# A change to a kernel

A Trainium2 kernel in Tile. Each change is traced through the code before it is run; then its result is given, and at the end why.

## The kernel

This version passes the check below.

~~~python
from contextlib import ExitStack
import concourse.bass as bass
import concourse.tile as tile
from concourse import mybir
from concourse.masks import make_identity
from concourse._compat import with_exitstack
F32 = mybir.dt.float32
AF = mybir.ActivationFunctionType
ALU = mybir.AluOpType
AX = mybir.AxisListType
P = 128
EPS = 1e-5
class Pipeline:
    def __init__(self):
        self.now = 0
        self.waiting = []
    def later(self, steps, fn):
        self.waiting.append((self.now + steps, fn))
    def step(self, fn):
        fn()
        self.now += 1
        self._run()
    def _run(self):
        due = [w for w in self.waiting if w[0] <= self.now]
        self.waiting = [w for w in self.waiting if w[0] > self.now]
        for _, fn in due:
            fn()
    def drain(self):
        while self.waiting:
            self.now += 1
            self._run()
@with_exitstack
def tile_transformer_block(ctx: ExitStack, tc: tile.TileContext, a: dict, out: bass.AP):
    nc = tc.nc
    x, cond = a["x"], a["ctx_768"]
    w = {k[len("L0_xattn_"):]: v for k, v in a.items() if k.startswith("L0_xattn_")}
    B, S, D = x.shape
    T, DC = cond.shape[1:]
    DA = w["sa_wq"].shape[1]
    DF = w["ff_w2"].shape[0]
    DH = 64
    NPAIR = DA // (2 * DH)
    NT = S // P
    GT = 4
    NG = NT // GT
    NC = D // P
    CC = DC // 2
    KP = T // 2
    QB = 256
    NQ = QB // P
    HB = 512
    NF = DF // P
    scale = DH ** -0.5
    const = ctx.enter_context(tc.tile_pool(name="const", bufs=1))
    wpool = ctx.enter_context(tc.tile_pool(name="w", bufs=6))
    p2 = ctx.enter_context(tc.tile_pool(name="p2", bufs=2))
    p4 = ctx.enter_context(tc.tile_pool(name="p4", bufs=4))
    small = ctx.enter_context(tc.tile_pool(name="small", bufs=4))
    ps_s = ctx.enter_context(tc.tile_pool(name="ps_s", bufs=2, space=bass.MemoryType.PSUM))
    ps_m = ctx.enter_context(tc.tile_pool(name="ps_m", bufs=2, space=bass.MemoryType.PSUM))
    ps_o = ctx.enter_context(tc.tile_pool(name="ps_o", bufs=2, space=bass.MemoryType.PSUM))
    def mm_tile(name):
        return ps_m.tile([P, HB], F32, tag="mm", name=name)
    def out_tile(name):
        return ps_o.tile([P, HB], F32, tag="po", name=name)
    flip = [0]
    def evacuate(dst, src):
        flip[0] ^= 1
        if flip[0]:
            nc.scalar.copy(dst, src)
        else:
            nc.vector.tensor_copy(dst, src)
    xt = {}
    for b in range(B):
        for g in range(NG):
            t = const.tile([P, GT, D], F32, tag=f"x{b}{g}", name=f"x{b}{g}")
            nc.sync.dma_start(
                out=t, in_=x[b, g * GT * P:(g + 1) * GT * P, :].rearrange("(t p) d -> p t d", p=P)
            )
            xt[b, g] = t
    names = ["ln1_g", "ln1_b", "ln2_g", "ln2_b", "ln3_g", "ln3_b", "ff_b1"]
    n_rows = sum(w[n].shape[0] // P for n in names)
    rows = const.tile([n_rows, P], F32, tag="rows", name="rows")
    row_of, r = {}, 0
    for n in names:
        k = w[n].shape[0] // P
        nc.scalar.dma_start(out=rows[r:r + k, :], in_=w[n].rearrange("(r p) -> r p", p=P))
        row_of[n] = r
        r += k
    bias = {}
    for n in ("sa_bo", "ca_bo", "ff_b2"):
        t = const.tile([P, D], F32, tag=n, name=n)
        nc.scalar.dma_start(out=t, in_=w[n].partition_broadcast(P))
        bias[n] = t
    def load_w(name, src, p):
        c = src.shape[0] // p
        t = wpool.tile([p, c, src.shape[1]], F32, tag="w", name=name)
        nc.sync.dma_start(out=t, in_=src.rearrange("(c p) f -> p c f", p=p))
        return t
    ws = {n: load_w(n, w[n], P) for n in ("sa_wq", "sa_wk", "sa_wv", "sa_wo")}
    ws["ca_wk"] = load_w("ca_wk", w["ca_wk"], CC)
    ws["ca_wv"] = load_w("ca_wv", w["ca_wv"], CC)
    ident = const.tile([P, P], F32, tag="ident", name="ident")
    make_identity(nc, ident)
    eps = const.tile([P, 1], F32, tag="eps", name="eps")
    nc.gpsimd.memset(eps, EPS)
    cols = const.tile([P, n_rows], F32, tag="cols", name="cols")
    pt = mm_tile("p_rows")
    nc.tensor.transpose(pt[:, :n_rows], rows, ident[:n_rows, :n_rows])
    nc.vector.tensor_copy(cols, pt[:, :n_rows])
    def layer_norm(b, ln, bo):
        g0, b0 = row_of[ln + "_g"], row_of[ln + "_b"]
        mv = small.tile([P, NT, 2], F32, tag="mv", name=f"mv_{ln}_{b}")
        for t in range(NT):
            st = small.tile([P, 6], F32, tag="st", name=f"st_{ln}_{b}_{t}")
            nc.vector.bn_stats(st, xt[b, t // GT][:, t % GT, :])
            nc.vector.bn_aggr(mv[:, t, :], st)
        std = small.tile([P, NT], F32, tag="std", name=f"std_{ln}_{b}")
        nc.scalar.activation(std, mv[:, :, 1], AF.Sqrt, bias=eps)
        rstd = small.tile([P, NT], F32, tag="rstd", name=f"rstd_{ln}_{b}")
        nc.vector.reciprocal(rstd, std)
        hT = p2.tile([P, NC, S], F32, tag="hT", name=f"hT_{ln}_{b}")
        for g in range(NG):
            xg = xt[b, g]
            xn = p2.tile([P, GT, D], F32, tag="xn", name=f"xn_{ln}_{b}_{g}")
            for i in range(GT):
                t = g * GT + i
                nc.vector.tensor_scalar(
                    xn[:, i, :], xg[:, i, :], mv[:, t, 0:1], rstd[:, t:t + 1],
                    op0=ALU.subtract, op1=ALU.mult,
                )
            nc.gpsimd.tensor_tensor(
                xg, xg, bias[bo].unsqueeze(1).to_broadcast([P, GT, D]), ALU.add
            )
            for c in range(NC):
                ph = mm_tile(f"ph_{ln}_{b}_{g}_{c}")
                for i in range(GT):
                    nc.tensor.transpose(
                        ph[:, i * P:(i + 1) * P], xn[:, i, c * P:(c + 1) * P], ident
                    )
                nc.vector.tensor_scalar(
                    hT[:, c, g * GT * P:(g + 1) * GT * P], ph,
                    cols[:, g0 + c:g0 + c + 1], cols[:, b0 + c:b0 + c + 1],
                    op0=ALU.mult, op1=ALU.add,
                )
        return hT
    ctxT = const.tile([CC, 2, B * T], F32, tag="ctxT", name="ctxT")
    def load_context():
        for b in range(B):
            cn = p2.tile([KP, 2, DC], F32, tag="xn", name=f"cn{b}")
            nc.scalar.dma_start(out=cn, in_=cond[b].rearrange("(t p) d -> p t d", p=KP))
            for c in range(2):
                pc = mm_tile(f"pc{b}{c}")
                for t in range(2):
                    nc.tensor.transpose(
                        pc[:CC, t * KP:(t + 1) * KP], cn[:, t, c * CC:(c + 1) * CC],
                        ident[:KP, :KP],
                    )
                evacuate(ctxT[:, c, b * T:(b + 1) * T], pc[:CC, :T])
    hT, vs, qk, oT = {}, {}, {}, {}
    def project_q(kind, b, pr, wq):
        q = p2.tile([P, S], F32, tag="QT", name=f"q_{kind}{b}_{pr}")
        h = hT[kind, b]
        for n in range(S // HB):
            pq = mm_tile(f"pq_{kind}{b}_{pr}_{n}")
            for c in range(NC):
                nc.tensor.matmul(
                    pq, lhsT=wq[:, c, pr * P:(pr + 1) * P], rhs=h[:, c, n * HB:(n + 1) * HB],
                    start=(c == 0), stop=(c == NC - 1),
                )
            nc.vector.tensor_scalar_mul(q[:, n * HB:(n + 1) * HB], pq, scale)
        return q
    def project_self(b, pr):
        h = hT["sa", b]
        q = project_q("sa", b, pr, ws["sa_wq"])
        k = p2.tile([P, S], F32, tag="KT", name=f"k_sa{b}_{pr}")
        for n in range(S // HB):
            pk = mm_tile(f"pk_sa{b}_{pr}_{n}")
            for c in range(NC):
                nc.tensor.matmul(
                    pk, lhsT=ws["sa_wk"][:, c, pr * P:(pr + 1) * P],
                    rhs=h[:, c, n * HB:(n + 1) * HB], start=(c == 0), stop=(c == NC - 1),
                )
            evacuate(k[:, n * HB:(n + 1) * HB], pk)
        if pr % 2 == 0:
            v = p2.tile([P, NT, 2 * P], F32, tag="V", name=f"v_sa{b}_{pr}")
            for t in range(0, NT, 2):
                pv = mm_tile(f"pv_sa{b}_{pr}_{t}")
                for i in range(2):
                    for c in range(NC):
                        nc.tensor.matmul(
                            pv[:, i * 2 * P:(i + 1) * 2 * P],
                            lhsT=h[:, c, (t + i) * P:(t + i + 1) * P],
                            rhs=ws["sa_wv"][:, c, pr * P:(pr + 2) * P],
                            start=(c == 0), stop=(c == NC - 1),
                        )
                evacuate(v[:, t:t + 2, :].rearrange("p t d -> p (t d)"), pv)
            vs["sa", b] = v
        qk["sa", b, pr] = (q, k, vs["sa", b], (pr % 2) * P)
    def project_cross(b, pr):
        q = project_q("ca", b, pr, ws["ca_wq"])
        k = p2.tile([P, T], F32, tag="KT", name=f"k_ca{b}_{pr}")
        pk = mm_tile(f"pk_ca{b}_{pr}")
        for c in range(2):
            nc.tensor.matmul(
                pk[:, :T], lhsT=ws["ca_wk"][:, c, pr * P:(pr + 1) * P],
                rhs=ctxT[:, c, b * T:(b + 1) * T], start=(c == 0), stop=(c == 1),
            )
        evacuate(k, pk[:, :T])
        if pr == 0:
            v = p2.tile([KP, 2, DA], F32, tag="V", name=f"v_ca{b}")
            for t in range(2):
                for n in range(DA // HB):
                    pv = mm_tile(f"pv_ca{b}_{t}_{n}")
                    for c in range(2):
                        nc.tensor.matmul(
                            pv[:KP, :],
                            lhsT=ctxT[:, c, b * T + t * KP:b * T + (t + 1) * KP],
                            rhs=ws["ca_wv"][:, c, n * HB:(n + 1) * HB],
                            start=(c == 0), stop=(c == 1),
                        )
                    evacuate(v[:, t, n * HB:(n + 1) * HB], pv[:KP, :])
            vs["ca", b] = v
        qk["ca", b, pr] = (q, k, vs["ca", b], pr * P)
    def softmax(u, q, k, t, n_keys):
        sc = [ps_s.tile([P, 2 * HB], F32, tag="s", name=f"s_{u}_{j}") for j in range(2)]
        for n in range(0, n_keys, HB):
            e = min(n + HB, n_keys)
            for j in range(2):
                r = slice(j * DH, (j + 1) * DH)
                nc.tensor.matmul(
                    sc[j][:, n:e], lhsT=q[r, t * P:(t + 1) * P], rhs=k[r, n:e],
                    start=True, stop=True,
                )
        probs = []
        for j in range(2):
            s = sc[j][:, :n_keys]
            neg = small.tile([P, 1], F32, tag="neg", name=f"neg_{u}_{j}")
            nc.vector.tensor_reduce(neg, s, AX.X, ALU.max, negate=True)
            pr = p4.tile([P, n_keys], F32, tag="P", name=f"p_{u}_{j}")
            den = small.tile([P, 1], F32, tag="den", name=f"den_{u}_{j}")
            nc.scalar.activation(pr, s, AF.Exp, bias=neg, accum_out=den)
            rden = small.tile([P, 1], F32, tag="rden", name=f"rden_{u}_{j}")
            nc.vector.reciprocal(rden, den)
            nc.gpsimd.tensor_scalar(pr, pr, rden, 1.0, op0=ALU.mult, op1=ALU.mult)
            probs.append(pr)
        return probs
    def transpose_probs(u, probs, pT, t, kp, nk):
        for i0 in range(0, 2 * nk, GT):
            pp = mm_tile(f"pp_{u}_{i0}")
            for i in range(GT):
                j, kt = divmod(i0 + i, nk)
                nc.tensor.transpose(
                    pp[:kp, i * P:(i + 1) * P], probs[j][:, kt * kp:(kt + 1) * kp], ident
                )
            evacuate(
                pT[:, i0:i0 + GT, t * P:(t + 1) * P],
                pp[:kp, :].rearrange("p (i q) -> p i q", i=GT),
            )
    def weigh_values(u, pT, v, v0, nk, dst):
        po = out_tile(f"po_{u}")
        for kt in range(nk):
            for j in range(2):
                nc.tensor.matmul(
                    po[j * DH:(j + 1) * DH, :QB],
                    lhsT=v[:, kt, v0 + j * DH:v0 + (j + 1) * DH],
                    rhs=pT[:, j * nk + kt, :],
                    start=(kt == 0), stop=(kt == nk - 1),
                )
        evacuate(dst, po[:, :QB])
    def project_out(kind, b, g):
        o, wo = oT[kind, b, g], ws[kind + "_wo"]
        for i in range(GT):
            py = out_tile(f"py_{kind}{b}_{g}_{i}")
            for pr in range(NPAIR):
                nc.tensor.matmul(
                    py[:, :D], lhsT=o[:, pr, i * P:(i + 1) * P], rhs=wo[:, pr, :],
                    start=(pr == 0), stop=(pr == NPAIR - 1),
                )
            xs = xt[b, g][:, i, :]
            nc.vector.tensor_tensor(xs, py[:, :D], xs, ALU.add)
    pipe = Pipeline()
    project = {"sa": project_self, "ca": project_cross}
    def norm_for(kind, b):
        ln, bo = {"sa": ("ln1", "sa_bo"), "ca": ("ln2", "ca_bo"), "ff": ("ln3", "ff_b2")}[kind]
        hT[kind, b] = layer_norm(b, ln, bo)
    def attend(kind, b, pr, meanwhile):
        q, k, v, v0 = qk.pop((kind, b, pr))
        n_keys, kp, nk = (S, P, NT) if kind == "sa" else (T, KP, 2)
        if pr == 0:
            for g in range(NG):
                oT[kind, b, g] = p2.tile([P, NPAIR, GT * P], F32, tag="oT", name=f"o_{kind}{b}_{g}")
        n_blocks = S // QB
        for blk in range(n_blocks):
            pT = p2.tile([kp, 2 * nk, QB], F32, tag="pT", name=f"pT_{kind}{b}_{pr}_{blk}")
            if blk == n_blocks - 1 and meanwhile:
                meanwhile()
            for i in range(NQ):
                t = blk * NQ + i
                u = f"{kind}{b}_{pr}_{t}"
                def step(u=u, t=t, i=i, pT=pT, blk=blk):
                    probs = softmax(u, q, k, t, n_keys)
                    pipe.later(2, lambda: transpose_probs(u, probs, pT, i, kp, nk))
                    if i == NQ - 1:
                        g, c = divmod(blk * QB, GT * P)
                        dst = oT[kind, b, g][:, pr, c:c + QB]
                        pipe.later(3, lambda: weigh_values(u, pT, v, v0, nk, dst))
                pipe.step(step)
    def finish(kind, b, then):
        for g in range(NG):
            project_out(kind, b, g)
        norm_for(then, b)
    norm_for("sa", 0)
    project["sa"](0, 0)
    def early():
        norm_for("sa", 1)
        load_context()
    pipe.later(4, early)
    jobs = [(kind, b, pr) for kind in ("sa", "ca") for b in range(B) for pr in range(NPAIR)]
    for n, (kind, b, pr) in enumerate(jobs):
        nxt = jobs[n + 1] if n + 1 < len(jobs) else None
        attend(kind, b, pr, (lambda nxt=nxt: project[nxt[0]](*nxt[1:])) if nxt else None)
        if (kind, b, pr) == ("sa", B - 1, NPAIR - 2):
            ws["ca_wq"] = load_w("ca_wq", w["ca_wq"], P)
            ws["ca_wo"] = load_w("ca_wo", w["ca_wo"], P)
        if pr == NPAIR - 1:
            pipe.later(
                3, lambda kind=kind, b=b: finish(kind, b, "ca" if kind == "sa" else "ff")
            )
        if (kind, b, pr) == ("ca", 0, 0):
            w1 = [load_w(f"ff_w1_{c}", w["ff_w1"][c * P:(c + 1) * P, :], P) for c in range(NC)]
            w2 = load_w("ff_w2", w["ff_w2"], P)
    pipe.drain()
    b1 = row_of["ff_b1"]
    for b in range(B):
        h = hT["ff", b]
        for g in range(NG):
            uT = p2.tile([P, NF, GT * P], F32, tag="oT", name=f"u{b}_{g}")
            tok = slice(g * GT * P, (g + 1) * GT * P)
            for f in range(NF):
                pa = ps_s.tile([P, 2, HB], F32, tag="s", name=f"pa{b}_{g}_{f}")
                for half in (1, 0):
                    for c in range(NC):
                        nc.tensor.matmul(
                            pa[:, half, :],
                            lhsT=w1[c][:, 0, half * DF + f * P:half * DF + (f + 1) * P],
                            rhs=h[:, c, tok], start=(c == 0), stop=(c == NC - 1),
                        )
                gate = p4.tile([P, HB], F32, tag="P", name=f"gate{b}_{g}_{f}")
                nc.scalar.activation(
                    gate, pa[:, 1, :], AF.Gelu, bias=cols[:, b1 + NF + f:b1 + NF + f + 1]
                )
                nc.vector.scalar_tensor_tensor(
                    uT[:, f, :], pa[:, 0, :], cols[:, b1 + f:b1 + f + 1], gate,
                    op0=ALU.add, op1=ALU.mult,
                )
            for i in range(GT):
                py = out_tile(f"pf{b}_{g}_{i}")
                for f in range(NF):
                    nc.tensor.matmul(
                        py[:, :D], lhsT=uT[:, f, i * P:(i + 1) * P], rhs=w2[:, f, :],
                        start=(f == 0), stop=(f == NF - 1),
                    )
                xs = xt[b, g][:, i, :]
                nc.vector.tensor_tensor(xs, py[:, :D], xs, ALU.add)
            nc.sync.dma_start(
                out=out[b, tok, :].rearrange("(t p) d -> p t d", p=P), in_=xt[b, g]
            )
_INS = [
    "x", "ctx_768",
    "L0_xattn_ln1_g", "L0_xattn_ln1_b", "L0_xattn_ln2_g", "L0_xattn_ln2_b",
    "L0_xattn_ln3_g", "L0_xattn_ln3_b",
    "L0_xattn_sa_wq", "L0_xattn_sa_wk", "L0_xattn_sa_wv", "L0_xattn_sa_wo", "L0_xattn_sa_bo",
    "L0_xattn_ca_wq", "L0_xattn_ca_wk", "L0_xattn_ca_wv", "L0_xattn_ca_wo", "L0_xattn_ca_bo",
    "L0_xattn_ff_w1", "L0_xattn_ff_b1", "L0_xattn_ff_w2", "L0_xattn_ff_b2",
]
def kernel(**inputs):
    import numpy as _np
    import concourse.bacc as _bacc
    from concourse.bass_utils import run_bass_kernel_spmd as _run
    nc = _bacc.Bacc("TRN2", target_bir_lowering=False, num_devices=1)
    arrays, args = {}, {}
    for name in _INS:
        v = _np.ascontiguousarray(inputs[name])
        arrays[f"in_{name}_dram"] = v
        args[name] = nc.dram_tensor(
            f"in_{name}_dram", v.shape, mybir.dt.from_np(v.dtype), kind="ExternalInput"
        ).ap()
    shape = arrays["in_x_dram"].shape
    out = nc.dram_tensor("out_0_dram", shape, F32, kind="ExternalOutput").ap()
    with tile.TileContext(nc) as tc:
        tile_transformer_block(tc, args, out)
    r = _run(nc, [arrays], core_ids=[0])
    return r.results[0]["out_0_dram"]
~~~

## The check

Each version is built for the chip and then run in the instruction-level simulator with its race detector on. The run must end, and the outputs must be finite and agree with the reference within bounds. A version can fail by a data race, a semaphore race, a deadlock, NaN or inf, wrong values, a read of memory that it has not written, or a refusal by the build. The simulator fills memory that was never written with NaN and refuses most reads of bytes that still belong to an earlier tile. Tile gives a tile its slot at its first write; tiles of one tag take their slots in the order in which the code first writes them, while other ready work may be reordered; a deadlock over slots is found when the kernel is built.

## Change 1, to the kernel above

~~~diff
--- before.py
+++ after.py
@@ -46,9 +46,13 @@
     NC = D // P
     CC = DC // 2
     KP = T // 2
+    KB = 32
+    NB = -(-T // KB)
+    VC = 2 * P
     QB = 256
     NQ = QB // P
     HB = 512
+    TG = HB // T
     NF = DF // P
     scale = DH ** -0.5
     const = ctx.enter_context(tc.tile_pool(name="const", bufs=1))
@@ -57,12 +61,11 @@
     p4 = ctx.enter_context(tc.tile_pool(name="p4", bufs=4))
     small = ctx.enter_context(tc.tile_pool(name="small", bufs=4))
     ps_s = ctx.enter_context(tc.tile_pool(name="ps_s", bufs=2, space=bass.MemoryType.PSUM))
-    ps_m = ctx.enter_context(tc.tile_pool(name="ps_m", bufs=2, space=bass.MemoryType.PSUM))
-    ps_o = ctx.enter_context(tc.tile_pool(name="ps_o", bufs=2, space=bass.MemoryType.PSUM))
+    ps_m = ctx.enter_context(tc.tile_pool(name="ps_m", bufs=4, space=bass.MemoryType.PSUM))
     def mm_tile(name):
         return ps_m.tile([P, HB], F32, tag="mm", name=name)
     def out_tile(name):
-        return ps_o.tile([P, HB], F32, tag="po", name=name)
+        return ps_m.tile([P, HB], F32, tag="mm", name=name)
     flip = [0]
     def evacuate(dst, src):
         flip[0] ^= 1
@@ -197,6 +200,27 @@
                 evacuate(v[:, t:t + 2, :].rearrange("p t d -> p (t d)"), pv)
             vs["sa", b] = v
         qk["sa", b, pr] = (q, k, vs["sa", b], (pr % 2) * P)
+    def project_values(b, n):
+        v = p2.tile([P, NB, VC], F32, tag="V", name=f"v_ca{b}_{n}")
+        nc.gpsimd.memset(v[:, NB - 1, :], 0.0)
+        for t in range(0, T, P):
+            m = min(P, T - t)
+            vn = p2.tile([P, VC], F32, tag="xn", name=f"vn{b}_{n}_{t}")
+            pv = mm_tile(f"pv_ca{b}_{t}_{n}")
+            for c in range(2):
+                nc.tensor.matmul(
+                    pv[:m, :VC], lhsT=ctxT[:, c, b * T + t:b * T + t + m],
+                    rhs=ws["ca_wv"][:, c, n * VC:(n + 1) * VC],
+                    start=(c == 0), stop=(c == 1),
+                )
+            evacuate(vn[:m, :], pv[:m, :VC])
+            for k in range(0, m, KB):
+                r = min(KB, m - k)
+                for a4 in range(P // KB):
+                    nc.sync.dma_start(
+                        out=v[a4 * KB:a4 * KB + r, (t + k) // KB, :], in_=vn[k:k + r, :]
+                    )
+        return v
     def project_cross(b, pr):
         q = project_q("ca", b, pr, ws["ca_wq"])
         k = p2.tile([P, T], F32, tag="KT", name=f"k_ca{b}_{pr}")
@@ -207,21 +231,9 @@
                 rhs=ctxT[:, c, b * T:(b + 1) * T], start=(c == 0), stop=(c == 1),
             )
         evacuate(k, pk[:, :T])
-        if pr == 0:
-            v = p2.tile([KP, 2, DA], F32, tag="V", name=f"v_ca{b}")
-            for t in range(2):
-                for n in range(DA // HB):
-                    pv = mm_tile(f"pv_ca{b}_{t}_{n}")
-                    for c in range(2):
-                        nc.tensor.matmul(
-                            pv[:KP, :],
-                            lhsT=ctxT[:, c, b * T + t * KP:b * T + (t + 1) * KP],
-                            rhs=ws["ca_wv"][:, c, n * HB:(n + 1) * HB],
-                            start=(c == 0), stop=(c == 1),
-                        )
-                    evacuate(v[:, t, n * HB:(n + 1) * HB], pv[:KP, :])
-            vs["ca", b] = v
-        qk["ca", b, pr] = (q, k, vs["ca", b], pr * P)
+        if pr % 2 == 0:
+            vs["ca", b] = project_values(b, pr // 2)
+        qk["ca", b, pr] = (q, k, vs["ca", b], pr % 2 * P)
     def softmax(u, q, k, t, n_keys):
         sc = [ps_s.tile([P, 2 * HB], F32, tag="s", name=f"s_{u}_{j}") for j in range(2)]
         for n in range(0, n_keys, HB):
@@ -268,6 +280,62 @@
                     start=(kt == 0), stop=(kt == nk - 1),
                 )
         evacuate(dst, po[:, :QB])
+    def cross_softmax(u, q, k, t0, nt):
+        sc = ps_s.tile([P, 2, HB], F32, tag="s", name=f"sc_{u}")
+        for i in range(nt):
+            for j in range(2):
+                r = slice(j * DH, (j + 1) * DH)
+                nc.tensor.matmul(
+                    sc[:, j, i * T:(i + 1) * T], lhsT=q[r, (t0 + i) * P:(t0 + i + 1) * P],
+                    rhs=k[r, :], start=True, stop=True,
+                )
+        neg = small.tile([P, 2, TG], F32, tag="neg", name=f"neg_{u}")
+        nc.vector.tensor_reduce(
+            neg[:, :, :nt], sc[:, :, :nt * T].rearrange("p j (i k) -> p j i k", k=T), AX.X, ALU.max,
+            negate=True,
+        )
+        pr = p4.tile([P, 2, TG, NB * KB], F32, tag="P", name=f"p_{u}")
+        nc.gpsimd.memset(pr[:, :, :, T:], 0.0)
+        den = small.tile([P, 2, TG], F32, tag="den", name=f"den_{u}")
+        for j in range(2):
+            for i in range(nt):
+                nc.scalar.activation(
+                    pr[:, j, i, :T], sc[:, j, i * T:(i + 1) * T], AF.Exp,
+                    bias=neg[:, j, i:i + 1], accum_out=den[:, j, i:i + 1],
+                )
+        rden = small.tile([P, 2, TG], F32, tag="rden", name=f"rden_{u}")
+        nc.vector.reciprocal(rden[:, :, :nt], den[:, :, :nt])
+        for j in range(2):
+            for i in range(nt):
+                nc.gpsimd.tensor_scalar(
+                    pr[:, j, i, :T], pr[:, j, i, :T], rden[:, j, i:i + 1], 1.0,
+                    op0=ALU.mult, op1=ALU.mult,
+                )
+        return pr
+    def cross_transpose(pr, pT, t0, nt):
+        for j in range(2):
+            nc.vector.transpose(
+                pT[:, j, :, t0 * KB:(t0 + nt) * KB].rearrange("p n (i q) -> p i n q", q=KB),
+                pr[:, j, :nt, :].rearrange("p i (n k) -> p i n k", k=KB),
+            )
+    def cross_values(u, pT, v, v0, dst):
+        po = [out_tile(f"po_{u}_{a4}") for a4 in range(P // KB)]
+        for n in range(NB):
+            for a4 in range(P // KB):
+                r = slice(a4 * KB, (a4 + 1) * KB)
+                for j in range(2):
+                    nc.tensor.matmul(
+                        po[a4][j * DH:(j + 1) * DH, :NT * KB],
+                        lhsT=v[r, n, v0 + j * DH:v0 + (j + 1) * DH], rhs=pT[r, j, n, :],
+                        start=(n == 0), stop=(n == NB - 1),
+                        tile_position=(a4 * KB, j * DH),
+                    )
+        for a4 in range(P // KB):
+            for g in range(NG):
+                evacuate(
+                    dst[g].rearrange("p (t a q) -> p t a q", a=P // KB, q=KB)[:, :, a4, :],
+                    po[a4][:, g * GT * KB:(g + 1) * GT * KB].rearrange("p (t q) -> p t q", q=KB),
+                )
     def project_out(kind, b, g):
         o, wo = oT[kind, b, g], ws[kind + "_wo"]
         for i in range(GT):
@@ -306,6 +374,24 @@
                         dst = oT[kind, b, g][:, pr, c:c + QB]
                         pipe.later(3, lambda: weigh_values(u, pT, v, v0, nk, dst))
                 pipe.step(step)
+    def attend_cross(b, pr, meanwhile):
+        q, k, v, v0 = qk.pop(("ca", b, pr))
+        if pr == 0:
+            for g in range(NG):
+                oT["ca", b, g] = p2.tile([P, NPAIR, GT * P], F32, tag="oT", name=f"o_ca{b}_{g}")
+        pT = p2.tile([P, 2, NB, NT * KB], F32, tag="pT", name=f"pT_ca{b}_{pr}")
+        groups = [(t, min(TG, NT - t)) for t in range(0, NT, TG)]
+        for n, (t0, nt) in enumerate(groups):
+            u = f"ca{b}_{pr}_{t0}"
+            if n == len(groups) - 1 and meanwhile:
+                meanwhile()
+            def step(u=u, t0=t0, nt=nt, last=(n == len(groups) - 1)):
+                probs = cross_softmax(u, q, k, t0, nt)
+                pipe.later(1, lambda: cross_transpose(probs, pT, t0, nt))
+                if last:
+                    dst = [oT["ca", b, g][:, pr, :] for g in range(NG)]
+                    pipe.later(2, lambda: cross_values(u, pT, v, v0, dst))
+            pipe.step(step)
     def finish(kind, b, then):
         for g in range(NG):
             project_out(kind, b, g)
@@ -319,7 +405,11 @@
     jobs = [(kind, b, pr) for kind in ("sa", "ca") for b in range(B) for pr in range(NPAIR)]
     for n, (kind, b, pr) in enumerate(jobs):
         nxt = jobs[n + 1] if n + 1 < len(jobs) else None
-        attend(kind, b, pr, (lambda nxt=nxt: project[nxt[0]](*nxt[1:])) if nxt else None)
+        ahead = (lambda nxt=nxt: project[nxt[0]](*nxt[1:])) if nxt else None
+        if kind == "sa":
+            attend(kind, b, pr, ahead)
+        else:
+            attend_cross(b, pr, ahead)
         if (kind, b, pr) == ("sa", B - 1, NPAIR - 2):
             ws["ca_wq"] = load_w("ca_wq", w["ca_wq"], P)
             ws["ca_wo"] = load_w("ca_wo", w["ca_wo"], P)
~~~

### Trace

1. Inventory, in diff order.
 - Constants `KB=32`, `NB`, `VC=256`, `TG=HB // T`.
 - PSUM: `ps_o` goes and `ps_m` has 4 bufs, so `out_tile` shares tag `mm`.
 - `project_values`: tags `V`, `xn`, `mm`, one Pool memset, DMAs on sync.
 - `project_cross`: v made for every even pr, offset `pr % 2 * P`.
 - `cross_softmax` (tags `s`, `neg`, `P`, `den`, `rden`), `cross_transpose` (VectorE 32x32), `cross_values` (four `mm` tiles, `tile_position`).
 - `attend_cross`: tags `oT`, `pT`, delays 1 and 2. The job loop dispatches by kind.

2. Shapes. The input program is not printed in full. The code forces S <= 1024 (`sc` is `[P, 2 * HB]`) and an even T; `DA // HB` suggests that DA is a multiple of 512. The trips below take S=1024, NT=8, NG=2, NPAIR=8, B=2, D=256 and, as an example, T=154: NB=5, padded width 160, TG=3, groups (0,3), (3,3), (6,2). The ceiling in NB and the zero padding suit a T that is no multiple of 32.

3. PSUM space. `ps_s` is 2 x 4 KiB, four banks; `ps_m` is four banks. The total is 8, as before.

4. Can the `mm` tag deadlock? `cross_values` holds four tiles at once, exactly the bufs. Its loop writes po[0] to po[3] at n=0 and finishes at n=4. Its inputs v and pT were produced by earlier code, so no fifth `mm` tile is needed in between. Each earlier `mm` tile is filled and evacuated by its own block. It closes.

5. Are all bytes of v written? Memset covers `v[:, 4, :]`. For t=0, m=128, k=0,32,64,96 fill blocks 0 to 3, each copied to partitions 0, 32, 64, 96. For t=128, m=26, r=26, block `(128+0)//32=4` gets 26 rows per group and rows 26 to 31 stay zero. The memset and the block 4 DMAs overlap, and Tile orders that write-after-write. `vn[:26]` is evacuated before `vn[0:26]` is read. Size is 5*256*4 = 5120 bytes, below the self-attention V tile's 8192.

6. Columns: n=pr//2 selects 256 columns of `ca_wv`, and `v0=(pr%2)*128` plus j*64 gives column pr*128+j*64. That matches the old `pr * P + j * DH`.

7. Scores: `sc[:, j, i*154:(i+1)*154]` ends at 462 < 512, and j selects its own bank, so the two 64-row tiles never share one. Each matmul is a complete group, so a later start in the bank clears bits but not data, as the Trainium skill's PSUM page states. The reduce reads `:nt*T`, 308 columns for the last group, all written.

8. Probabilities: memset writes columns 154 to 159 and the activations write 0 to 153 for i < nt. `den[:, :, :nt]` is filled before the reciprocal. For nt=2, index i=2 stays unwritten apart from padding, and the transpose reads `:nt` only. GpSimd touches SBUF only. The tile is 2*3*160*4=3840 bytes against the 4096 of self-attention.

9. Transpose mapping: input (p, i, n, k) and output (p, i, n, q) both have shape [128, nt, 5, 32]. Blockwise, partition a*32+k of pT holds at t*32+q the probability of key n*32+k for query t*128+a*32+q. The VectorE page says this transpose works in 32x32 blocks, which is what the code uses. Ranges 0:96, 96:192, 192:256 cover all 256 columns. Both APs have three free dims. The skill does not state the builder's shape rule for this call.

10. Matmul: row group a4 pairs `v[r, n]` with `pT[r, j, n, :]`, the same keys; padded keys multiply zero by zero. K=32 at rows a4*32 and M=64 at column j*64 agree with the operand and output start partitions. Could different row tiles write one bank? Each a4 has its own bank in `po[a4]`. Column tiles j=0,1 share a bank on different quadrants, which the PSUM page allows, and their starts clear different quadrants. It closes.

11. Evacuation: `dst[g]` viewed (t a q) at a4 receives columns g*128 to g*128+127 as (t q), which is query (4g+t)*128+a4*32+q. Both are [128, 4, 32].

12. Pipeline: let sa(1,7)'s last step be n. Its transposes run after step n+1 and its weigh after n+2. `finish("sa", 1)` is queued at now=n+1, so it runs after n+3, the last group of ca(0,0). The first write of oT ca0 is in `cross_values`, queued at n+3 with delay 2, so after step n+4. The two oT slots are therefore released first. The same spacing holds for ca0 to ca1. `cross_transpose` runs directly after its own step; `cross_values` runs after the following step and is listed ahead of that step's transpose. Two pT slots suffice.

13. V slots: v for ca(0, n=1) is written during ca(0,1)'s last group and takes the slot of sa(1, pr 6), last read by the weigh after n+2. Later, each v two back has been consumed one step into the next pair. hT["ca", 1] exists before `project_cross(1, 0)`.

14. Weights: w1_0, w1_1 and w2 are loaded after ca(0,0). sa_wo was last read by the finish after n+3, which is before those loads. w2 is a seventh tile and must await ca_wk or ca_wv, read until `project_cross(1, 7)` or `(1, 6)`. Does its waiting DMA on sync block the newly added v copies behind it, whose results the intervening PE work needs? In strict code order that would be a cycle. Slot order binds only tiles of tag `w`, and no later tile has that tag. The v copies write tag `V` and are ready work, which Tile may place ahead of the w2 load that has no slot. It closes on that rule, and is the most delicate point.

15. Forecast: no fault was found. The riskiest accesses are the v copies on sync behind w2, closed by the reordering of ready work, and the four-bank row-tiled accumulation, closed by `po = [out_tile(...) for a4 ...]` with exactly four bufs. A residual risk is whether the builder accepts the four-dimensional VectorE transpose. A pass is expected.

Verdict before the run: it passes the check (chance of passing: 80 in 100).

### Result

The version passed the check. It also gave the right result on a Trainium2 chip.

## Why change 1 passed

A near version was refused by the build:

~~~text
ValueError: Not enough space for pool "small" with 1.375 kb per partition, max_allocated=0 in MemoryType.SB. There was 1.28125 kb per partition left
  Pool allocated at kernel.py:62
  line 482, in kernel: tile_transformer_block(tc, args, out)
~~~

From that version to this one:

~~~diff
--- before.py
+++ after.py
@@ -290,5 +290,5 @@
                     rhs=k[r, :], start=True, stop=True,
                 )
-        neg = small.tile([P, 2, TG], F32, tag="cneg", name=f"neg_{u}")
+        neg = small.tile([P, 2, TG], F32, tag="neg", name=f"neg_{u}")
         nc.vector.tensor_reduce(
             neg[:, :, :nt], sc[:, :, :nt * T].rearrange("p j (i k) -> p j i k", k=T), AX.X, ALU.max,
@@ -297,5 +297,5 @@
         pr = p4.tile([P, 2, TG, NB * KB], F32, tag="P", name=f"p_{u}")
         nc.gpsimd.memset(pr[:, :, :, T:], 0.0)
-        den = small.tile([P, 2, TG], F32, tag="cden", name=f"den_{u}")
+        den = small.tile([P, 2, TG], F32, tag="den", name=f"den_{u}")
         for j in range(2):
             for i in range(nt):
@@ -304,5 +304,5 @@
                     bias=neg[:, j, i:i + 1], accum_out=den[:, j, i:i + 1],
                 )
-        rden = small.tile([P, 2, TG], F32, tag="crden", name=f"rden_{u}")
+        rden = small.tile([P, 2, TG], F32, tag="rden", name=f"rden_{u}")
         nc.vector.reciprocal(rden[:, :, :nt], den[:, :, :nt])
         for j in range(2):
~~~

The place that could most easily have broken is SBUF space in pool `small`, which has `bufs=4`. `cross_softmax` needs three new statistics tiles of shape `[P, 2, TG]`.

The near version gave them their own tags `cneg`, `cden` and `crden`. The build asked for 1.375 kb (1408 bytes) with 1.28125 kb (1312 bytes) left, so it was 96 bytes over. The sum reproduces this with NT=8 and slots padded to 32 bytes: `mv` takes 64, and `st`, `std`, `rstd`, `neg`, `den`, `rden` and the three new tags take 32 each. That is 352, times 4 buffers 1408. The padding is inferred from this match.

This version uses `tag="neg"`, `tag="den"` and `tag="rden"`. A `[P, 2, TG]` tile of up to 32 bytes fits the padded slot that the `[P, 1]` tiles already have. The pool then needs 256 times 4, or 1024 bytes, which fits in 1312.

Sharing is also safe for the data. Each tile is last read inside its own `softmax` or `cross_softmax` call, by the `Exp` activation, the reciprocal or the Pool multiply, so a reused slot waits only for earlier code. The deciding rule, that tags take separate slots and all must fit, comes from the message and the code.

The trace in hindsight. The forecast was right. The deciding space question was never put: step 1 lists `neg`, `den` and `rden`, and step 8 checks only which bytes of `den` are written. The sum for `small`, 1024 bytes against 1312, is missing, so the pass was reached without closing the risk that the near run exposes.

Steps 2, 4, 5, 7, 8, 9 and 12 (its three groups per pair) rest on the example T=154, a guess, since the input shapes are not printed; NT=8 is supported by the message's 1408 bytes. Step 14 rests on ready `V` copies going ahead of the waiting `w2` load.

The result settles the doubt of steps 9 and 15 over the VectorE transpose's shape, and shows that no deadlock came from `w2` or from the four `mm` tiles.

To carry over. When a change adds small tiles to a pool of several buffers in a nearly full SBUF, check whether each uses an existing tag or a new one, and count a new tag at its padded size times `bufs`. Then check that the shared slots' earlier readers are done.
